# A change to a kernel

A Trainium2 kernel in raw Bass. Each change is traced through the code before it is run; then its result is given, and at the end why.

## The inputs

From the reference program:

~~~python
kernel_name = 'mk_vit_tower_cls_d1_tok_img512_r4_086c2f'
~~~

The reference program's inputs, by name, type and shape:

~~~text
x: float32 [64, 2, 104, 104]
cls_tok: float32 [1, 1, 128]
L0_tok_gamma: float32 [10, 104, 104]
L0_tok_beta: float32 [10, 104, 104]
L0_tok_W: float32 [128, 10, 8, 8]
L0_tok_b: float32 [128]
L0_attn_Wq: float32 [128, 128]
L0_attn_Wk: float32 [128, 128]
L0_attn_Wv: float32 [128, 128]
L0_attn_memory0: float32 [128, 128]
L0_ffn_W: float32 [7, 160, 160]
L0_ffn_b: float32 [7, 160]
~~~

## The kernel

This version passes the check below. Parts that the changes do not touch are left out, as marked.

~~~python
from contextlib import ExitStack
import concourse.bass as bass
from concourse import mybir
F32 = mybir.dt.float32
F32R = mybir.dt.float32r
ALU = mybir.AluOpType
ACT = mybir.ActivationFunctionType
AX = mybir.AxisListType
P = 128
B = 64
E = 128
S = 104
HALF = 4
N = S // (2 * HALF)
PATCHES = N * N
SHIFTS = 5
LR = 0.01
LN_EPS = 1e-5
TOK_EPS = 1e-7
PIXELS = 2 * SHIFTS * S * S
TILES = (PATCHES + 1) // 2
PER_GROUP = 4
GROUPS = (TILES + PER_GROUP - 1) // PER_GROUP
TOKENS = 2 * PER_GROUP
COLS = TOKENS * B
EARLY = 7
LEAD = 2
START = -LEAD * PER_GROUP
CONV_END = 71
ROW_SLOTS = 4
ROW = (N + N + 1) * B
RING = 2 * N
G_SLOTS = 10
VALUE_SLOTS = 6
STATE_SLOTS = 4
H_SLOTS = 4
H2_SLOTS = 4
OUT_SLOTS = 3
PRODUCTS = 3
TERM_ROWS = PRODUCTS * TOKENS * 2
STAT_CHUNKS = [(0, 28), (28, 24), (52, 12), (64, 16), (80, 12), (92, 12)]
STATS = [(0, 4, "mid", 3), (100, 4, "mid", 3), (0, 4, "edge", 2), (100, 4, "edge", 2),
         (4, 48, "edge", 3), (52, 48, "edge", 3)] + [(4 * q, 4, "mid", 5) for q in range(1, 25)]
WQ, WK, WV, MEM, IDENT, SAME, BIAS, OWN = range(8)
def tokens_of(g):
    return range(TOKENS * g, min(TOKENS * g + TOKENS, PATCHES))
def tiles_of(g):
    return range(PER_GROUP * g, min(PER_GROUP * g + PER_GROUP, TILES))
def pieces(g):
    cuts, out = [tokens_of(g)[0], tokens_of(g)[-1] + 1], []
    cuts[1:1] = [t for t in tokens_of(g)[1:] if t % RING == 0]
    for a, z in zip(cuts, cuts[1:]):
        mid = a + (z - a + 1) // 2 if z - a > 4 else z
        out += [(a, mid - a)] + ([(mid, z - mid)] if mid < z else [])
    return out
def conv_items(g):
    return [(g, s, a, n) for s in range(SHIFTS) for a, n in pieces(g)]
LATE_ITEMS = [item for g in range(EARLY, GROUPS) for item in conv_items(g)]
LATE_COST = [n for _, _, _, n in LATE_ITEMS]
def late_item_step(i):
    share = sum(LATE_COST[:i]) / sum(LATE_COST)
    first = 0.14
    if share < first:
        return START + int(share / first * -START)
    return int((share - first) / (1 - first) * CONV_END)
ITEM_STEPS = [late_item_step(i) for i in range(len(LATE_ITEMS))]
GROUP_STEP = {g: max(st for (gi, _, _, _), st in zip(LATE_ITEMS, ITEM_STEPS) if gi == g) for g in range(EARLY, GROUPS)}
def last_group_of_row(r):
    return (N * r + N - 1) // TOKENS
def scale_step(r, s):
    g = last_group_of_row(r - 2)
    if g < EARLY:
        return START
    return 1 + max(st for (gi, si, _, _), st in zip(LATE_ITEMS, ITEM_STEPS) if gi == g and si == s)
EARLY_ROWS = 5
LATE_SCALES = [(r, s, scale_step(r, s)) for r in range(EARLY_ROWS, N) for s in range(SHIFTS)]
def tower(nc, x_rows, x_windows, first_offsets, gamma, beta, weight, smalls, cls_tok, out, parked):
    with ExitStack() as ctx:
        def sb(name, shape, dtype=F32):
            return ctx.enter_context(nc.sbuf_tensor(name, shape, dtype))
        def pb(name):
            return ctx.enter_context(nc.psum_tensor(name, [P, 512], F32))
        def sem(name):
            return ctx.enter_context(nc.semaphore(name))
# ... lines 85 to 91 left out
        g_t = sb("g_t", [P, G_SLOTS, COLS])
# ... lines 93 to 96 left out
        state = sb("state", [P, STATE_SLOTS, 2, E])
# ... lines 98 to 123 left out
        cls_result = sb("cls_result", [P, E])
# ... lines 125 to 127 left out
        rho = sb("rho", [P, TILES + 1])
# ... lines 129 to 132 left out
        ln2_gain = sb("ln2_gain", [P, TILES + 1])
        ln2_shift = sb("ln2_shift", [P, TILES + 1])
# ... lines 135 to 137 left out
        h2 = [spare[:, (H_SLOTS + i) * width:(H_SLOTS + i + 1) * width] for i in range(H2_SLOTS)]
        result = [spare[:, (H_SLOTS + H2_SLOTS + i) * width:(H_SLOTS + H2_SLOTS + i + 1) * width]
                  for i in range(OUT_SLOTS)]
# ... lines 141 to 144 left out
        out_ps = [pb("out0"), pb("out1")]
# ... lines 146 to 157 left out
        stored = [sem(f"stored{i}") for i in range(OUT_SLOTS)]
        cls_stored = sem("cls_stored")
# ... lines 160 to 202 left out
        state_ready = sem("state_ready")
        out_done = sem("out_done")
        h2_ready = sem("h2_ready")
        ln2_stats_ready = sem("ln2_stats_ready")
        ln2_mv_ready = sem("ln2_mv_ready")
        ln2_var_ready = sem("ln2_var_ready")
        ln2_rstd_ready = sem("ln2_rstd_ready")
        ln2_affine_ready = sem("ln2_affine_ready")
        result_ready = sem("result_ready")
        def tile_no(t):
            return t + 2
        def ln2_cols(g):
            return (0 if g == 0 else tiles_of(g)[0] + 1), tiles_of(g)[-1] + 2
        def wait_scaled(eng, s, a, n):
            last = (a + n - 1) // N
            if a // N == 0:
                eng.wait_ge(scaled_first, s + 1)
            if last > 0:
                eng.wait_ge(scaled_rows, SHIFTS * (last - 1) + s + 1)
        def wait_group(eng, g):
            if g < EARLY:
                eng.wait_ge(g_whole, g + 1)
            else:
                eng.wait_ge(g_ready, g + 1)
        def tile_of(buf, slots, t):
            at = (t % PER_GROUP) * E
            return buf[t // PER_GROUP % slots][:, at:at + E]
        def scale_shift(eng, r, s):
            offsets = (r if s < 3 else r - 1) % ROW_SLOTS
            right = N + (s - 1) % 2
            window = rows[:, r % ROW_SLOTS, 0:N] if s == 0 else rows[:, offsets, right:right + N]
            gains = gam[:, s, r * N:r * N + N].unsqueeze(2).to_broadcast([P, N, B])
            at = r % 2 * N
            return eng.tensor_tensor(scaled[:, s, at:at + N], window, gains, ALU.mult)
        block = ctx.enter_context(nc.Block())
        @block.sync
        def _(sp):
            def load_row(r):
                if r >= ROW_SLOTS:
                    sp.wait_ge(scaled_rows, SHIFTS * (r - 3))
                sp.dma_start(rows[:, r % ROW_SLOTS], x_windows[:, r]).then_inc(row_in[r % ROW_SLOTS], 16)
            def load_images(i):
                row, count = STAT_CHUNKS[i]
                sp.dma_start(images[:, row:row + count], x_rows[:, row:row + count]).then_inc(images_in[i], 16)
            def mix(t):
                sp.wait_ge(vr_ready, tile_no(t))
                if t >= 0:
                    sp.dma_start(mixed[0:B, t % VALUE_SLOTS], values[0:B, t % VALUE_SLOTS]).then_inc(
                        mixed_in[t % VALUE_SLOTS], 16)
                if t + 1 < TILES:
                    after = (t + 1) % VALUE_SLOTS
                    sp.dma_start(mixed[B:P, after], values[B:P, t % VALUE_SLOTS]).then_inc(mixed_in[after], 16)
            def store(g):
                sp.wait_ge(result_ready, g + 1)
                count = len(tiles_of(g))
                block_of = result[g % OUT_SLOTS].rearrange("p (k e) -> p k e", e=E)
                for half in range(2 if count > 1 else 1):
                    sp.dma_start(out[:, bass.ds(1 + TOKENS * g + half, count, 2)],
                                 block_of[half * B:half * B + B, 0:count]).then_inc(stored[g % OUT_SLOTS], 16)
            sp.dma_start(gam[:], gamma).then_inc(gamma_in, 16)
            sp.dma_start(rows[:, ROW_SLOTS - 1, N:2 * N + 1], first_offsets).then_inc(first_offsets_in, 16)
            load_row(0)
            sp.dma_start(wt[:], weight).then_inc(weight_in, 16)
            load_images(0)
            load_row(1)
            sp.dma_start(bet[:], beta).then_inc(beta_in, 16)
            load_images(1)
            load_row(2)
            for i in range(2, len(STAT_CHUNKS)):
                load_images(i)
            sp.wait_ge(scaled_first, SHIFTS)
            load_row(3)
            mix(-1)
            for r in range(4, EARLY_ROWS):
                load_row(r)
            next_row = EARLY_ROWS
            for t in range(START, TILES + 2):
                while next_row < N and (next_row - 3 < EARLY_ROWS or scale_step(next_row - 3, SHIFTS - 1) < t):
                    load_row(next_row)
                    next_row += 1
                if 0 <= t + PER_GROUP < TILES:
                    mix(t + PER_GROUP)
                if t % PER_GROUP == 0 and t // PER_GROUP >= 3:
                    g = t // PER_GROUP - 3
                    if g == 0:
                        sp.wait_ge(result_ready, 1)
                        sp.dma_start(out[:, 0], cls_result[B:P]).then_inc(cls_stored, 16)
                    store(g)
            for g in range((TILES + 1) // PER_GROUP - 2, GROUPS):
                store(g)
            for i in range(OUT_SLOTS):
                total = sum(16 * (2 if len(tiles_of(g)) > 1 else 1) for g in range(GROUPS) if g % OUT_SLOTS == i)
                sp.wait_ge(stored[i], total)
            sp.wait_ge(cls_stored, 16)
        @block.tensor
        def _(pe):
            def conv(item):
                g, s, a, n = item
                if s == 0 and a == tokens_of(g)[0] and g >= 2:
                    pe.wait_ge(g_ready, g - 1)
                wait_scaled(pe, s, a, n)
                at, first = (a - tokens_of(g)[0]) * B, s == 0 and a == tokens_of(g)[0]
                last = pe.matmul(conv_ps[g % 2][:, at:at + n * B], wt[:, s], scaled[:, s, a % RING:a % RING + n],
                                 start=first, stop=(g < EARLY and s == SHIFTS - 1), skip_group_check=True)
                if a + n == tokens_of(g)[-1] + 1:
                    last.then_inc(conv_step, 1)
                    if s == SHIFTS - 1 and g >= EARLY:
                        cols = len(tokens_of(g)) * B
                        pe.matmul(conv_ps[g % 2][:, 0:cols], terms[:, g], own_scales[:, 0:cols], start=False, stop=True,
                                  skip_group_check=True).then_inc(group_done, 1)
            def conv_shifts(g, a, z):
                for item in conv_items(g):
                    if a <= item[1] < z:
                        conv(item)
            def late_conv(t, half):
                share = [i for i, st in enumerate(ITEM_STEPS) if st == t]
                mid = (len(share) + 1) // 2
                for i in share[:mid] if half == 0 else share[mid:]:
                    conv(LATE_ITEMS[i])
            def early(g):
                if g > 0:
                    pe.wait_ge(g_whole, g)
                pe.matmul(terms_ps[:, 0:COLS], terms[:, g], own_scales[:], start=True, stop=True).then_inc(early_terms, 1)
            def turn(g):
                wait_group(pe, g)
                if g > 0:
                    pe.wait_ge(h_ready, g)
                for i in range(len(tiles_of(g))):
                    last = pe.transpose(turn_ps[:, i * E:i * E + E], g_t[:, g % G_SLOTS, i * E:i * E + E], small[:, IDENT])
                last.then_inc(turned, 1)
            def vr(t):
                g, at = t // PER_GROUP, (t % PER_GROUP) * E
                pe.wait_ge(low_ready, g + 1)
                pe.wait_ge(vr_ready, tile_no(t) - 1)
                for i, (x, w) in enumerate(((g_low, w_high), (g_high, w_low), (g_high, w_high))):
                    last = pe.matmul(vr_ps[:, 0:2 * E], x[:, g % 2, at:at + E], w[:], start=(i == 0), stop=(i == 2))
                last.then_inc(vr_done, 1)
            def update(t):
                pe.wait_ge(state_ready, tile_no(t) - 1)
                pe.wait_ge(mixed_in[t % VALUE_SLOTS], 32 * (t // VALUE_SLOTS + 1))
                last = pe.matmul(state_ps[:, 0:E], mixed[:, t % VALUE_SLOTS, 0], mixed[:, t % VALUE_SLOTS, 1],
                                 start=False, stop=False, skip_group_check=True)
                if t < TILES - 1:
                    last = pe.matmul(state_ps[:, E:2 * E], values[:, t % VALUE_SLOTS, 0], values[:, t % VALUE_SLOTS, 1],
                                     start=False, stop=False, skip_group_check=True)
                last.then_inc(state_done, 1)
            def read(t):
                pe.wait_ge(state_ready, tile_no(t))
                if t > 0:
                    pe.wait_ge(h2_ready, tile_no(t - 2))
                at = (t % PER_GROUP) * E
                pe.matmul(out_ps[t % 2][:, 0:2 * E], g_t[:, t // PER_GROUP % G_SLOTS, at:at + E],
                          state[:, t % STATE_SLOTS], start=True, stop=True).then_inc(out_done, 1)
            def step(t):
                g, i = t // PER_GROUP, t % PER_GROUP
                if t >= 0:
                    update(t)
                if i == 0 and g + LEAD < GROUPS:
                    turn(g + LEAD)
                late_conv(t, 0)
                if 0 <= t + PER_GROUP < TILES:
                    vr(t + PER_GROUP)
                if i == 1 and g + LEAD + 1 < EARLY:
                    early(g + LEAD + 1)
                late_conv(t, 1)
                if t >= 0:
                    read(t)
            pe.wait_ge(small_in, 16)
            pe.wait_ge(centered, 3)
            pe.matmul(out_ps[0][:, 0:E], wk_c[:], wq_c[:], start=True, stop=True, skip_group_check=True)
            pe.matmul(out_ps[0][:, E:2 * E], center[:], small[:, WV], start=True, stop=True,
                      skip_group_check=True).then_inc(products_done, 1)
            pe.matmul(state_ps[:, 0:E], wq_c[:], small[:, MEM], start=True, stop=False, skip_group_check=True)
            pe.matmul(state_ps[:, E:2 * E], wq_c[:], small[:, MEM], start=False, stop=False, skip_group_check=True)
            pe.wait_ge(weight_in, 16)
            conv_shifts(0, 0, SHIFTS)
            pe.wait_ge(cls_t_ready, 1)
            pe.wait_ge(w_vr_ready, 2)
            pe.matmul(vr_ps[:, 0:2 * E], cls_t[:], w_vr[:], start=True, stop=True).then_inc(vr_done, 1)
            conv_shifts(1, 0, SHIFTS)
            pe.wait_ge(vr_ready, 1)
            pe.matmul(state_ps[:, E:2 * E], values[:, VALUE_SLOTS - 1, 0], values[:, VALUE_SLOTS - 1, 1], start=False,
                      stop=False, skip_group_check=True).then_inc(state_done, 1)
            pe.wait_ge(gamma_in, 16)
            pe.wait_ge(beta_in, 16)
# ... lines 388 to 401 left out
            pe.matmul(out_ps[1][:, 0:E], cls_t[:], state[:, STATE_SLOTS - 1, 1], start=True,
                      stop=True).then_inc(out_done, 1)
            for g in range(3, EARLY - 1):
                conv_shifts(g, 0, SHIFTS)
            conv_shifts(EARLY - 1, 0, 2)
            pe.wait_ge(sums_ready, 2)
            pe.matmul(out_ps[0][:, 2 * E:2 * E + 2], small[:, SAME], sums[:], start=True,
                      stop=True).then_inc(image_sums_done, 1)
            conv_shifts(EARLY - 1, 2, 4)
            pe.wait_ge(scale_cols_ready, 2)
            pe.matmul(out_ps[0][:, 0:B], scale_cols[:], small[:, IDENT, 0:B], start=True,
                      stop=True).then_inc(scale_rows_done, 1)
            conv_shifts(EARLY - 1, 4, SHIFTS)
            pe.wait_ge(own_scales_ready, 1)
# ... lines 416 to 421 left out
        def _(act):
            def group_out(g):
                cols = len(tokens_of(g)) * B
                if g < EARLY:
                    act.wait_ge(conv_step, SHIFTS * (g + 1))
                else:
                    act.wait_ge(group_done, g - EARLY + 1)
                if g >= G_SLOTS:
                    act.wait_ge(out_done, tile_no(tiles_of(g - G_SLOTS)[-1]))
                act.copy(g_t[:, g % G_SLOTS, 0:cols], conv_ps[g % 2][:, 0:cols]).then_inc(g_ready, 1)
            def high(g):
                wait_group(act, g)
                if g >= 2:
                    act.wait_ge(vr_done, tile_no(tiles_of(g - 2)[-1]))
                cols = len(tiles_of(g)) * E
                act.copy(g_high[:, g % 2, 0:cols], g_t[:, g % G_SLOTS, 0:cols]).then_inc(high_ready, 1)
            def rows_out(g):
                act.wait_ge(turned, g + 1)
                if g >= H_SLOTS:
                    act.wait_ge(h2_ready, tile_no(tiles_of(g - H_SLOTS)[-1]))
                cols = len(tiles_of(g)) * E
                act.activation(h[g % H_SLOTS][:, 0:cols], turn_ps[:, 0:cols], ACT.Identity,
                               scale=moments[:, 4:5]).then_inc(h_ready, 1)
            def values_out(t):
                act.wait_ge(vr_done, tile_no(t))
                act.wait_ge(rho_ready, t // PER_GROUP + 2)
                act.activation(values[:, t % VALUE_SLOTS].rearrange("p a e -> p (a e)"), vr_ps[:, 0:2 * E], ACT.Identity,
                               scale=rho[:, t + 1:t + 2]).then_inc(vr_ready, 1)
            def state_out(t):
                act.wait_ge(state_done, tile_no(t))
                act.copy(state[:, t % STATE_SLOTS].rearrange("p a e -> p (a e)"),
                         state_ps[:, 0:2 * E]).then_inc(state_ready, 1)
            def finish(t):
                g = t // PER_GROUP
                act.wait_ge(ln2_affine_ready, g + 1)
                if t == tiles_of(g)[0] and g >= OUT_SLOTS:
                    act.wait_ge(stored[g % OUT_SLOTS], 32 * (g // OUT_SLOTS))
                last = act.activation(tile_of(result, OUT_SLOTS, t), tile_of(h2, H2_SLOTS, t), ACT.Identity,
                                      scale=ln2_gain[:, t + 1:t + 2], bias=ln2_shift[:, t + 1:t + 2])
                if t == tiles_of(g)[-1]:
                    last.then_inc(result_ready, 1)
            def finish_cls():
                act.wait_ge(ln2_affine_ready, 1)
                act.activation(cls_result[:], cls_h2[:], ACT.Identity, scale=ln2_gain[:, 0:1], bias=ln2_shift[:, 0:1])
            def step(t):
                g, i = t // PER_GROUP, t % PER_GROUP
                if t >= 0:
                    state_out(t)
                if i == 0 and g + LEAD < GROUPS:
                    high(g + LEAD)
                if t < 0 and i == 0:
                    rows_out(g + LEAD)
                if 0 <= t + PER_GROUP < TILES:
                    values_out(t + PER_GROUP)
                if t >= 0 and i == 0 and g + LEAD < GROUPS:
                    rows_out(g + LEAD)
                if i == 1 and g >= 2:
                    for k in tiles_of(g - 2)[:2]:
                        finish(k)
                if i >= 2 and g >= 2:
                    finish(tiles_of(g - 2)[i])
                if t == 2 * PER_GROUP - 1:
                    finish_cls()
                for done, st in GROUP_STEP.items():
                    if st == t:
                        group_out(done)
            act.dma_start(small[:], smalls).then_inc(small_in, 16)
            act.dma_start(cls_col[:], cls_tok.rearrange("(e o) -> e o", o=1)).then_inc(cls_in, 16)
            act.dma_start(cls_h[B:P], cls_tok.partition_broadcast(B)).then_inc(cls_in, 16)
            act.wait_ge(zeros_ready, 1)
            act.copy(terms[:], zeros[:].unsqueeze(1).to_broadcast([P, GROUPS, E])).then_inc(terms_zero, 1)
            act.wait_ge(products_done, 1)
            act.copy(w_vr[:, 0:E], out_ps[0][:, 0:E]).then_inc(w_vr_ready, 1)
            act.mul(w_vr[:, E:2 * E], out_ps[0][:, E:2 * E], LR).then_inc(w_vr_ready, 1)
            act.wait_ge(w_vr_ready, 2)
            act.copy(w_high[:], w_vr[:]).then_inc(w_high_ready, 1)
# ... lines 498 to 500 left out
            act.activation(values[:, VALUE_SLOTS - 1].rearrange("p a e -> p (a e)"), vr_ps[:, 0:2 * E], ACT.Identity,
                           scale=rho[:, 0:1]).then_inc(vr_ready, 1)
            group_out(1)
            act.wait_ge(state_done, 1)
            act.copy(state[:, STATE_SLOTS - 1, 1], state_ps[:, E:2 * E]).then_inc(state_ready, 1)
            for blk, ps in enumerate((turn_ps, terms_ps)):
                count = P if blk == 0 else PATCHES - P
# ... lines 508 to 516 left out
            full = PATCHES // TOKENS
            for prod, part in enumerate((0, 0, 1)):
                at, src = prod * 2 * TOKENS, parked[0:full * TOKENS, :, part].rearrange("(g j) k e -> (j k) g e", j=TOKENS)
                act.dma_start(terms[at:at + 2 * TOKENS, 0:full].bitcast(F32), src).then_inc(terms_in, 16)
                act.dma_start(terms[at:at + 2, full].bitcast(F32), parked[full * TOKENS, :, part]).then_inc(terms_in, 16)
            for g in range(2, EARLY):
                group_out(g)
            for t in range(START, TILES):
                step(t)
            for k in range(tiles_of((TILES - 1) // PER_GROUP - 2)[0], TILES):
                finish(k)
        @block.vector
        def _(dve):
            def whole(g):
                dve.wait_ge(early_terms, g + 1)
                dve.wait_ge(g_ready, g + 1)
                dve.tensor_tensor(g_t[:, g % G_SLOTS], terms_ps[:, 0:COLS], g_t[:, g % G_SLOTS],
                                  ALU.add).then_inc(g_whole, 1)
            def ln1_stats_of(g, tiles, last=False):
                dve.wait_ge(h_ready, g + 1)
                for t in tiles:
                    op = dve.bn_stats(ln1_stats[:, t + 1], tile_of(h, H_SLOTS, t))
                if last:
                    op.then_inc(ln1_stats_ready, 1)
            def ln1_moments(g):
                dve.wait_ge(ln1_stats_ready, g + 2)
                for t in tiles_of(g):
                    last = dve.bn_aggr(ln1_mv[:, t + 1], ln1_stats[:, t + 1])
                last.then_inc(ln1_mv_ready, 1)
            def ln1_variance(g):
                a, z = tiles_of(g)[0] + 1, tiles_of(g)[-1] + 2
                dve.wait_ge(ln1_mv_ready, g + 2)
                dve.tensor_scalar(ln1_var[:, a:z], ln1_mv[:, a:z, 1], powers[:, 7:8], moments[:, 3:4], ALU.add,
                                  ALU.mult).then_inc(ln1_var_ready, 1)
            def add_out(t):
                dve.wait_ge(out_done, tile_no(t))
                if t % PER_GROUP == 0 and t // PER_GROUP >= H2_SLOTS:
                    dve.wait_ge(result_ready, t // PER_GROUP - H2_SLOTS + 1)
                for half in range(2):
                    a = half * B
                    last = dve.scalar_tensor_tensor(tile_of(h2, H2_SLOTS, t)[a:a + B],
                                                    out_ps[t % 2][a:a + B, half * E:half * E + E], rho[a:a + B, t + 1:t + 2],
                                                    tile_of(h, H_SLOTS, t)[a:a + B], ALU.mult, ALU.add)
                last.then_inc(h2_ready, 1)
            def ln2_stats_of(t):
                dve.wait_ge(h2_ready, tile_no(t))
                dve.bn_stats(ln2_stats[:, t + 1], tile_of(h2, H2_SLOTS, t)).then_inc(ln2_stats_ready, 1)
            def ln2_moments(g):
                a, z = ln2_cols(g)
                dve.wait_ge(ln2_stats_ready, z)
                for c in range(a, z):
                    last = dve.bn_aggr(ln2_mv[:, c], ln2_stats[:, c])
                last.then_inc(ln2_mv_ready, 1)
            def ln2_variance(g):
                a, z = ln2_cols(g)
                dve.wait_ge(ln2_mv_ready, g + 1)
                dve.tensor_scalar(ln2_var[:, a:z], ln2_mv[:, a:z, 1], LN_EPS, None, ALU.add).then_inc(ln2_var_ready, 1)
            def ln2_affine(g):
                a, z = ln2_cols(g)
                dve.wait_ge(ln2_rstd_ready, g + 1)
                dve.tensor_scalar(ln2_gain[:, a:z], ln2_rstd[:, a:z], 1.0, None, ALU.add)
                dve.scalar_tensor_tensor(ln2_shift[:, a:z], ln2_mv[:, a:z, 0], -1.0, ln2_rstd[:, a:z], ALU.mult,
                                         ALU.mult).then_inc(ln2_affine_ready, 1)
            def step(t):
                g, i = t // PER_GROUP, t % PER_GROUP
                ahead = g + LEAD
                if i == 2 and ahead < GROUPS and len(tiles_of(ahead)) > 1:
                    ln1_stats_of(ahead, tiles_of(ahead)[3:], last=True)
                if 0 < t <= TILES:
                    add_out(t - 1)
                if 1 < t <= TILES:
                    ln2_stats_of(t - 2)
                if i == 1 and ahead < GROUPS:
                    ln1_stats_of(ahead, tiles_of(ahead)[:3], last=len(tiles_of(ahead)) == 1)
                if i == 1 and g >= 1:
                    ln2_moments(g - 1)
                    ln2_variance(g - 1)
                if i == 2 and ahead < GROUPS:
                    ln1_moments(ahead)
                    ln1_variance(ahead)
                if i == 2 and ahead + 1 < EARLY:
                    whole(ahead + 1)
                if i == 3 and g >= 1:
                    ln2_affine(g - 1)
            dve.memset(zeros[:], 0.0).then_inc(zeros_ready, 1)
            dve.memset(cls_t[:], 0.0).then_inc(cls_padded, 1)
            dve.memset(cls_h[0:B], 0.0)
            dve.memset(cls_h2[0:B], 0.0)
            dve.memset(scale_cols[:], 0.0).then_inc(scale_cols_zero, 1)
            dve.memset(ones[:], 1.0)
            dve.memset(powers[:, 7:8], LN_EPS).then_inc(consts_ready, 1)
            dve.wait_ge(small_in, 16)
            for i, w in enumerate((WQ, WK)):
                dve.bn_stats(w_stats[:, i], small[:, w]).then_inc(weight_stats_done, 1)
            dve.tensor_scalar(center[:], small[:, IDENT], -1.0 / E, None, ALU.add).then_inc(centered, 1)
            dve.wait_ge(weight_stats_done, 2)
            for i in range(2):
# ... lines 614 to 623 left out
            dve.wait_ge(ln1_mv_ready, 1)
            dve.tensor_scalar(ln1_var[:, 0:1], ln1_mv[:, 0, 1:2], LN_EPS, None, ALU.add).then_inc(ln1_var_ready, 1)
            dve.wait_ge(gamma_in, 16)
            dve.wait_ge(row_in[0], 16)
# ... lines 628 to 633 left out
            for i, (row, count) in enumerate(STAT_CHUNKS):
# ... lines 635 to 649 left out
                if i == 3:
                    dve.wait_ge(out_done, 1)
                    dve.scalar_tensor_tensor(cls_h2[B:P], out_ps[1][B:P, 0:E], rho[B:P, 0:1], cls_h[B:P], ALU.mult,
                                             ALU.add).then_inc(h2_ready, 1)
            last_stats.then_inc(stats_step, 1)
            dve.wait_ge(h2_ready, 1)
            dve.bn_stats(ln2_stats[:, 0], cls_h2[:]).then_inc(ln2_stats_ready, 1)
            dve.wait_ge(stats_step, 1)
            dve.tensor_tensor(stat_tmp[:, 0], stats[:, :, 1], stat_w[:, 0], ALU.mult)
            dve.tensor_tensor(stat_tmp[:, 2], stats[:, :, 2], stat_w[:, 1], ALU.mult).then_inc(stats_step, 1)
            dve.wait_ge(stats_step, 2)
            dve.tensor_reduce(sums[:, 0:1], stat_tmp[:, 0], AX.X, ALU.add).then_inc(sums_ready, 1)
            dve.tensor_tensor(stat_tmp[:, 1], stat_tmp[:, 0], stats[:, :, 1], ALU.mult).then_inc(stats_step, 1)
            dve.wait_ge(stats_step, 3)
            dve.tensor_tensor(stat_tmp[:, 0], stat_tmp[:, 1], stat_tmp[:, 2], ALU.add).then_inc(stats_step, 1)
            dve.wait_ge(stats_step, 4)
            dve.tensor_reduce(sums[:, 1:2], stat_tmp[:, 0], AX.X, ALU.add).then_inc(sums_ready, 1)
            dve.wait_ge(image_sums_done, 1)
            dve.tensor_scalar(moments[:, 0:2], out_ps[0][:, 2 * E:2 * E + 2], 1.0 / PIXELS, None,
                              ALU.mult).then_inc(stats_step, 1)
            dve.wait_ge(stats_step, 5)
            dve.tensor_tensor(moments[:, 2:3], moments[:, 0:1], moments[:, 0:1], ALU.mult).then_inc(stats_step, 1)
            dve.wait_ge(stats_step, 6)
            dve.scalar_tensor_tensor(moments[:, 3:4], moments[:, 1:2], TOK_EPS, moments[:, 2:3], ALU.add,
                                     ALU.subtract).then_inc(image_var_ready, 1)
            dve.tensor_scalar(moments[:, 6:7], moments[:, 0:1], -1.0, None, ALU.mult).then_inc(stats_step, 1)
            dve.wait_ge(image_power_ready, 1)
            dve.wait_ge(stats_step, 7)
# ... lines 678 to 684 left out
            dve.wait_ge(scale_parts_step, 2)
            dve.tensor_copy(by_row[:, 1], scale_low[:].unsqueeze(1).to_broadcast([P, TOKENS, 2])).then_inc(
                scale_cols_ready, 2)
            dve.wait_ge(scale_rows_done, 1)
            dve.tensor_tensor(own_scales[:].rearrange("p (j b) -> p j b", b=B),
                              out_ps[0][:, 0:B].unsqueeze(1).to_broadcast([P, TOKENS, B]),
                              small[:, OWN, 0:TOKENS].unsqueeze(2).to_broadcast([P, TOKENS, B]),
                              ALU.mult).then_inc(own_scales_ready, 1)
            whole(0)
            for t in range(START, TILES + 1):
                step(t)
            last = GROUPS - 1
            ln2_stats_of(TILES - 1)
            ln2_moments(last)
            ln2_variance(last)
            ln2_affine(last - 1)
            ln2_affine(last)
        @block.gpsimd
        def _(pool):
            def scale(r, s):
                if s == 0:
                    pool.wait_ge(row_in[r % ROW_SLOTS], 16 * (r // ROW_SLOTS + 1))
                if r >= 2:
                    pool.wait_ge(conv_step, SHIFTS * last_group_of_row(r - 2) + s + 1)
                scale_shift(pool, r, s).then_inc(scaled_rows, 1)
            def low(g):
                pool.wait_ge(high_ready, g + 1)
                cols = len(tiles_of(g)) * E
                pool.tensor_tensor(g_low[:, g % 2, 0:cols], g_t[:, g % G_SLOTS, 0:cols], g_high[:, g % 2, 0:cols],
                                   ALU.subtract).then_inc(low_ready, 1)
            def ln1_power(g):
                a, z = tiles_of(g)[0] + 1, tiles_of(g)[-1] + 2
                pool.wait_ge(ln1_var_ready, g + 2)
                pool.tensor_tensor(rho[:, a:z], ln1_var[:, a:z], powers[:, 0:z - a], ALU.pow).then_inc(rho_ready, 1)
            def ln2_power(g):
                a, z = ln2_cols(g)
                pool.wait_ge(ln2_var_ready, g + 1)
                pool.tensor_tensor(ln2_rstd[:, a:z], ln2_var[:, a:z], powers[:, 0:z - a],
                                   ALU.pow).then_inc(ln2_rstd_ready, 1)
            def step(t):
                g, i = t // PER_GROUP, t % PER_GROUP
                if i == 0 and g + LEAD < GROUPS:
                    low(g + LEAD)
                if i == 2 and g >= 1:
                    ln2_power(g - 1)
                if i == 3 and g + LEAD < GROUPS:
                    ln1_power(g + LEAD)
                for r, s, st in LATE_SCALES:
                    if st == t:
                        scale(r, s)
            pool.memset(powers[:, 0:6], -0.5)
            pool.memset(powers[:, 6:7], 0.5).then_inc(consts_ready, 1)
            for a, z in ((0, 2), (2, 4), (4, 6), (6, len(STATS))):
                _, n_rows, cols, w = STATS[a]
                count = n_rows * (S - 2 * HALF if cols == "mid" else 2 * HALF)
                pool.memset(stat_w[:, 0, 2 * a:2 * z], float(w * count // 2))
                last = pool.memset(stat_w[:, 1, 2 * a:2 * z], float(w))
            last.then_inc(consts_ready, 1)
            pool.wait_ge(consts_ready, 3)
            pool.wait_ge(ln1_var_ready, 1)
            pool.tensor_tensor(rho[:, 0:1], ln1_var[:, 0:1], powers[:, 0:1], ALU.pow).then_inc(rho_ready, 1)
            pool.wait_ge(gamma_in, 16)
            for r in range(1, EARLY_ROWS):
                for s in range(SHIFTS):
                    if r == EARLY_ROWS - 1 and s == 2:
                        pool.wait_ge(image_var_ready, 1)
                        pool.tensor_tensor(moments[:, 4:6], moments[:, 3:4].to_broadcast([P, 2]), powers[:, 5:7],
                                           ALU.pow).then_inc(image_power_ready, 1)
                    scale(r, s)
            for t in range(START, TILES + 1):
                step(t)
            ln2_power(GROUPS - 2)
            ln2_power(GROUPS - 1)
def kernel(x, cls_tok, L0_tok_gamma, L0_tok_beta, L0_tok_W, L0_tok_b, L0_attn_Wq, L0_attn_Wk, L0_attn_Wv,
           L0_attn_memory0, L0_ffn_W, L0_ffn_b):
    import numpy as np
    import concourse.bacc as bacc
    from concourse.bass_utils import run_bass_kernel_spmd
    def windows(a):
        m = a.shape[0]
        a = a.reshape(m, 2, N, 2, HALF, N, 2, HALF)
        return a.transpose(3, 6, 1, 4, 7, 0, 2, 5).reshape(P, m, N, N)
    x, gamma, beta, w = (np.asarray(a) for a in (x, L0_tok_gamma, L0_tok_beta, L0_tok_W))
    patches = windows(x).transpose(0, 2, 3, 1)
    offsets = np.zeros((P, N + 1, N + 1, B), np.float32)
    for a in range(2):
        for b in range(2):
            q, src = 32 * (2 * a + b), 32 * (2 * (1 - a) + (1 - b))
            offsets[q:q + 32, 1 - a:1 - a + N, 1 - b:1 - b + N] = patches[src:src + 32]
    smalls = np.zeros((P, 8, E), np.float32)
    smalls[:, WQ], smalls[:, WK] = np.asarray(L0_attn_Wq), np.asarray(L0_attn_Wk)
    smalls[:, WV], smalls[:, MEM] = np.asarray(L0_attn_Wv).T, np.asarray(L0_attn_memory0).T
    smalls[:, IDENT] = np.eye(P)
    smalls[:, SAME] = np.kron(np.eye(B), np.ones((2, 1)))[:, list(range(B)) * 2]
    smalls[0, BIAS] = np.asarray(L0_tok_b)
    smalls[0:TERM_ROWS, OWN, 0:TOKENS] = np.tile(np.repeat(np.eye(TOKENS), 2, axis=0), (PRODUCTS, 1))
    arrays = {
        "x_rows": x.reshape(P, S, S),
        "x_windows": np.concatenate([patches, offsets[:, 1:]], axis=2),
        "first_offsets": offsets[:, 0],
        "gamma": windows(gamma.reshape(SHIFTS, 2, S, S)).reshape(P, SHIFTS, PATCHES),
        "beta": windows(beta.reshape(SHIFTS, 2, S, S)).reshape(P, SHIFTS, PATCHES),
        "weight": w.reshape(E, SHIFTS, 2, 2, HALF, 2, HALF).transpose(3, 5, 2, 4, 6, 1, 0).reshape(P, SHIFTS, E),
        "smalls": smalls,
        "cls_tok": np.asarray(cls_tok).reshape(E),
    }
    nc = bacc.Bacc("TRN2", target_bir_lowering=False, num_devices=1)
    in_map, args = {}, []
    for name, a in arrays.items():
        in_map[name] = np.ascontiguousarray(a)
        args.append(nc.dram_tensor(name, in_map[name].shape, F32, kind="ExternalInput").ap())
    args.append(nc.dram_tensor("out", (B, PATCHES + 1, E), F32, kind="ExternalOutput").ap())
    args.append(nc.dram_tensor("parked", (PATCHES, 2, 2, E), F32, kind="Internal").ap())
    tower(nc, *args)
    return run_bass_kernel_spmd(nc, [in_map], core_ids=[0]).results[0]["out"]
~~~

## The check

Each version is built for the chip and then run in the instruction-level simulator with its race detector on. The run must end, and the outputs must be finite and agree with the reference within bounds. A version can fail by a data race, a semaphore race, a deadlock, NaN or inf, wrong values, a read of memory that it has not written, or a refusal by the build. The simulator fills memory that was never written with NaN and refuses most reads of bytes that still belong to an earlier tile.

## Change 1, to the kernel above

~~~diff
--- before.py
+++ after.py
@@ -32,9 +32,9 @@
 RING = 2 * N
 G_SLOTS = 10
 VALUE_SLOTS = 6
-STATE_SLOTS = 4
+STATE_SLOTS = 9
 H_SLOTS = 4
-H2_SLOTS = 4
+H2_SLOTS = 3
 OUT_SLOTS = 3
 PRODUCTS = 3
 TERM_ROWS = PRODUCTS * TOKENS * 2
@@ -72,6 +72,24 @@
     if g < EARLY:
         return START
     return 1 + max(st for (gi, si, _, _), st in zip(LATE_ITEMS, ITEM_STEPS) if gi == g and si == s)
+PAIRS_FROM = TILES - 9
+def read_batch(t):
+    if t == TILES - 1:
+        return range(t, t + 1)
+    if t >= PAIRS_FROM:
+        return range(t - 1, t + 1) if (t - PAIRS_FROM) % 2 else range(0)
+    return range(t - PER_GROUP + 1, t + 1) if t % PER_GROUP == PER_GROUP - 1 else range(0)
+def add_step(t):
+    if t == TILES - 1:
+        return t + 1
+    return t + 2 if t >= PAIRS_FROM else t + PER_GROUP
+SECOND_LAST = GROUPS - 2
+def moments_step(g):
+    return add_step(tiles_of(g)[-1]) + 1
+def affine_step(g):
+    return moments_step(g) + (2 if tiles_of(g)[-1] < PAIRS_FROM else 1)
+def finish_step(t):
+    return affine_step(t // PER_GROUP) + (1, 1, 3, 4)[t % PER_GROUP]
 EARLY_ROWS = 5
 LATE_SCALES = [(r, s, scale_step(r, s)) for r in range(EARLY_ROWS, N) for s in range(SHIFTS)]
 def tower(nc, x_rows, x_windows, first_offsets, gamma, beta, weight, smalls, cls_tok, out, parked):
@@ -209,6 +227,7 @@
         ln2_rstd_ready = sem("ln2_rstd_ready")
         ln2_affine_ready = sem("ln2_affine_ready")
         result_ready = sem("result_ready")
+        second_last_ready = sem("second_last_ready")
         def tile_no(t):
             return t + 2
         def ln2_cols(g):
@@ -253,7 +272,10 @@
                     after = (t + 1) % VALUE_SLOTS
                     sp.dma_start(mixed[B:P, after], values[B:P, t % VALUE_SLOTS]).then_inc(mixed_in[after], 16)
             def store(g):
-                sp.wait_ge(result_ready, g + 1)
+                if g == SECOND_LAST:
+                    sp.wait_ge(second_last_ready, 1)
+                else:
+                    sp.wait_ge(result_ready, g + 1 if g < SECOND_LAST else g)
                 count = len(tiles_of(g))
                 block_of = result[g % OUT_SLOTS].rearrange("p (k e) -> p k e", e=E)
                 for half in range(2 if count > 1 else 1):
@@ -282,14 +304,15 @@
                     next_row += 1
                 if 0 <= t + PER_GROUP < TILES:
                     mix(t + PER_GROUP)
-                if t % PER_GROUP == 0 and t // PER_GROUP >= 3:
-                    g = t // PER_GROUP - 3
-                    if g == 0:
-                        sp.wait_ge(result_ready, 1)
-                        sp.dma_start(out[:, 0], cls_result[B:P]).then_inc(cls_stored, 16)
+                for g in range(GROUPS):
+                    if finish_step(tiles_of(g)[-1]) + 1 == t:
+                        if g == 0:
+                            sp.wait_ge(result_ready, 1)
+                            sp.dma_start(out[:, 0], cls_result[B:P]).then_inc(cls_stored, 16)
+                        store(g)
+            for g in range(GROUPS):
+                if finish_step(tiles_of(g)[-1]) + 1 >= TILES + 2:
                     store(g)
-            for g in range((TILES + 1) // PER_GROUP - 2, GROUPS):
-                store(g)
             for i in range(OUT_SLOTS):
                 total = sum(16 * (2 if len(tiles_of(g)) > 1 else 1) for g in range(GROUPS) if g % OUT_SLOTS == i)
                 sp.wait_ge(stored[i], total)
@@ -348,11 +371,14 @@
                 last.then_inc(state_done, 1)
             def read(t):
                 pe.wait_ge(state_ready, tile_no(t))
-                if t > 0:
-                    pe.wait_ge(h2_ready, tile_no(t - 2))
-                at = (t % PER_GROUP) * E
-                pe.matmul(out_ps[t % 2][:, 0:2 * E], g_t[:, t // PER_GROUP % G_SLOTS, at:at + E],
-                          state[:, t % STATE_SLOTS], start=True, stop=True).then_inc(out_done, 1)
+                g, at = t // PER_GROUP, (t % PER_GROUP) * E
+                if at == 0 and g > 0:
+                    pe.wait_ge(h2_ready, tile_no(PER_GROUP * (g - 1) - 1))
+                for half in range(2 if t < TILES - 1 else 1):
+                    a = half * B
+                    last = pe.matmul(out_ps[g % 2][a:a + B, at:at + E], g_t[:, g % G_SLOTS, at + a:at + a + B],
+                                     state[:, t % STATE_SLOTS, half], start=True, stop=True, skip_group_check=True)
+                last.then_inc(out_done, 1)
             def step(t):
                 g, i = t // PER_GROUP, t % PER_GROUP
                 if t >= 0:
@@ -366,7 +392,8 @@
                     early(g + LEAD + 1)
                 late_conv(t, 1)
                 if t >= 0:
-                    read(t)
+                    for k in read_batch(t):
+                        read(k)
             pe.wait_ge(small_in, 16)
             pe.wait_ge(centered, 3)
             pe.matmul(out_ps[0][:, 0:E], wk_c[:], wq_c[:], start=True, stop=True, skip_group_check=True)
@@ -475,13 +502,11 @@
                     values_out(t + PER_GROUP)
                 if t >= 0 and i == 0 and g + LEAD < GROUPS:
                     rows_out(g + LEAD)
-                if i == 1 and g >= 2:
-                    for k in tiles_of(g - 2)[:2]:
+                if t == finish_step(0):
+                    finish_cls()
+                for k in range(TILES):
+                    if finish_step(k) == t and k // PER_GROUP != SECOND_LAST:
                         finish(k)
-                if i >= 2 and g >= 2:
-                    finish(tiles_of(g - 2)[i])
-                if t == 2 * PER_GROUP - 1:
-                    finish_cls()
                 for done, st in GROUP_STEP.items():
                     if st == t:
                         group_out(done)
@@ -523,8 +548,9 @@
                 group_out(g)
             for t in range(START, TILES):
                 step(t)
-            for k in range(tiles_of((TILES - 1) // PER_GROUP - 2)[0], TILES):
-                finish(k)
+            for k in range(TILES):
+                if finish_step(k) >= TILES and k // PER_GROUP != SECOND_LAST:
+                    finish(k)
         @block.vector
         def _(dve):
             def whole(g):
@@ -549,15 +575,12 @@
                 dve.tensor_scalar(ln1_var[:, a:z], ln1_mv[:, a:z, 1], powers[:, 7:8], moments[:, 3:4], ALU.add,
                                   ALU.mult).then_inc(ln1_var_ready, 1)
             def add_out(t):
+                g, at, a = t // PER_GROUP, (t % PER_GROUP) * E, P if t < TILES - 1 else B
                 dve.wait_ge(out_done, tile_no(t))
-                if t % PER_GROUP == 0 and t // PER_GROUP >= H2_SLOTS:
-                    dve.wait_ge(result_ready, t // PER_GROUP - H2_SLOTS + 1)
-                for half in range(2):
-                    a = half * B
-                    last = dve.scalar_tensor_tensor(tile_of(h2, H2_SLOTS, t)[a:a + B],
-                                                    out_ps[t % 2][a:a + B, half * E:half * E + E], rho[a:a + B, t + 1:t + 2],
-                                                    tile_of(h, H_SLOTS, t)[a:a + B], ALU.mult, ALU.add)
-                last.then_inc(h2_ready, 1)
+                if t % PER_GROUP == 0 and g >= H2_SLOTS:
+                    dve.wait_ge(result_ready, g - H2_SLOTS + 1)
+                dve.scalar_tensor_tensor(tile_of(h2, H2_SLOTS, t)[0:a], out_ps[g % 2][0:a, at:at + E], rho[0:a, t + 1:t + 2],
+                                         tile_of(h, H_SLOTS, t)[0:a], ALU.mult, ALU.add).then_inc(h2_ready, 1)
             def ln2_stats_of(t):
                 dve.wait_ge(h2_ready, tile_no(t))
                 dve.bn_stats(ln2_stats[:, t + 1], tile_of(h2, H2_SLOTS, t)).then_inc(ln2_stats_ready, 1)
@@ -582,22 +605,26 @@
                 ahead = g + LEAD
                 if i == 2 and ahead < GROUPS and len(tiles_of(ahead)) > 1:
                     ln1_stats_of(ahead, tiles_of(ahead)[3:], last=True)
-                if 0 < t <= TILES:
-                    add_out(t - 1)
-                if 1 < t <= TILES:
-                    ln2_stats_of(t - 2)
+                for k in range(TILES):
+                    if add_step(k) == t - 1:
+                        ln2_stats_of(k)
+                for k in range(TILES):
+                    if add_step(k) == t:
+                        add_out(k)
                 if i == 1 and ahead < GROUPS:
                     ln1_stats_of(ahead, tiles_of(ahead)[:3], last=len(tiles_of(ahead)) == 1)
-                if i == 1 and g >= 1:
-                    ln2_moments(g - 1)
-                    ln2_variance(g - 1)
+                for k in range(GROUPS):
+                    if moments_step(k) == t:
+                        ln2_moments(k)
+                        ln2_variance(k)
                 if i == 2 and ahead < GROUPS:
                     ln1_moments(ahead)
                     ln1_variance(ahead)
                 if i == 2 and ahead + 1 < EARLY:
                     whole(ahead + 1)
-                if i == 3 and g >= 1:
-                    ln2_affine(g - 1)
+                for k in range(GROUPS):
+                    if affine_step(k) == t:
+                        ln2_affine(k)
             dve.memset(zeros[:], 0.0).then_inc(zeros_ready, 1)
             dve.memset(cls_t[:], 0.0).then_inc(cls_padded, 1)
             dve.memset(cls_h[0:B], 0.0)
@@ -691,14 +718,14 @@
                               small[:, OWN, 0:TOKENS].unsqueeze(2).to_broadcast([P, TOKENS, B]),
                               ALU.mult).then_inc(own_scales_ready, 1)
             whole(0)
-            for t in range(START, TILES + 1):
+            for t in range(START, affine_step(GROUPS - 1) + 1):
                 step(t)
-            last = GROUPS - 1
-            ln2_stats_of(TILES - 1)
-            ln2_moments(last)
-            ln2_variance(last)
-            ln2_affine(last - 1)
-            ln2_affine(last)
+            dve.wait_ge(ln2_affine_ready, SECOND_LAST + 1)
+            dve.wait_ge(stored[SECOND_LAST % OUT_SLOTS], 32 * (SECOND_LAST // OUT_SLOTS))
+            for t in tiles_of(SECOND_LAST):
+                last = dve.tensor_scalar(tile_of(result, OUT_SLOTS, t), tile_of(h2, H2_SLOTS, t), ln2_gain[:, t + 1:t + 2],
+                                         ln2_shift[:, t + 1:t + 2], ALU.mult, ALU.add)
+            last.then_inc(second_last_ready, 1)
         @block.gpsimd
         def _(pool):
             def scale(r, s):
@@ -725,8 +752,9 @@
                 g, i = t // PER_GROUP, t % PER_GROUP
                 if i == 0 and g + LEAD < GROUPS:
                     low(g + LEAD)
-                if i == 2 and g >= 1:
-                    ln2_power(g - 1)
+                for k in range(GROUPS):
+                    if affine_step(k) - 1 == t:
+                        ln2_power(k)
                 if i == 3 and g + LEAD < GROUPS:
                     ln1_power(g + LEAD)
                 for r, s, st in LATE_SCALES:
@@ -751,10 +779,8 @@
                         pool.tensor_tensor(moments[:, 4:6], moments[:, 3:4].to_broadcast([P, 2]), powers[:, 5:7],
                                            ALU.pow).then_inc(image_power_ready, 1)
                     scale(r, s)
-            for t in range(START, TILES + 1):
+            for t in range(START, affine_step(GROUPS - 1)):
                 step(t)
-            ln2_power(GROUPS - 2)
-            ln2_power(GROUPS - 1)
 def kernel(x, cls_tok, L0_tok_gamma, L0_tok_beta, L0_tok_W, L0_tok_b, L0_attn_Wq, L0_attn_Wk, L0_attn_Wv,
            L0_attn_memory0, L0_ffn_W, L0_ffn_b):
     import numpy as np
~~~

### Trace

1. Hunks in order.
   - Constants: STATE_SLOTS 4→9 (`state`), H2_SLOTS 4→3 (`h2`, which moves `result` in `spare`).
   - New helpers: `PAIRS_FROM`, `read_batch`, `add_step`, `moments_step`, `affine_step`, `finish_step`.
   - New semaphore `second_last_ready`; `store` waits on it for group 20.
   - SP store schedule now follows `finish_step`.
   - `read`: writes `out_ps[g % 2]`, columns `at:at+E`, in two 64-partition halves; its `h2_ready` wait happens once per group.
   - PE step: reads issued in batches.
   - ACT: `finish` and `finish_cls` follow `finish_step`, and group 20 is skipped.
   - `add_out`: one DVE instruction over 128 partitions (64 for tile 84).
   - DVE step: stats come before adds, by `add_step`; moments and affine by their own steps.
   - DVE tail: group 20's result is made on DVE.
   - Pool: `ln2_power` at `affine_step - 1`, tail removed.

2. Constants. N = 104 // 8 = 13, PATCHES = 169, TILES = 85, GROUPS = 22. Group 21 is tile 84 alone, with one token. SECOND_LAST = 20 (tiles 80..83). PAIRS_FROM = 85 - 9 = 76.

3. Schedule by hand.
   - `read_batch`: step 3 reads 0..3, step 75 reads 72..75, step 76 reads none, step 77 reads 76,77, step 79 reads 78,79, then 81, 83, and step 84 reads tile 84.
   - `add_step`: tile 0 at 4, 72 at 76, 73 at 77, 74 at 78, 75 at 79. From tile 76 the lag is 2: 76 at 78, 77 at 79, 78 at 80, 79 at 81, 82 at 84, 83 at 85, and 84 at 85.
   - Steps 78 and 79 therefore each hold two adds: 74 and 76, then 75 and 77. The DVE order is 72, 73, 74, 76, 75, 77. It is not tile order.

4. Does the state ring survive batching? `state_out(t)` waits only for `state_done` at tile_no(t), which update(t) raises. PE matmuls start and complete in program order, as the Trainium skill's TensorE page states, so reads issued before update(t) are complete. At step t the oldest unread tile is no older than t-4, and slot t % 9 last held t-9. The class row sits in slot 8 and is read before the loop; tile 8 is the next writer. This closes.

5. New read operands. `g_t[..., at+a:at+a+B]` gives 64 stationary columns, and the output starts at partition 0 or 64, both legal column positions. Tile 84 runs one half with columns 0:64, which is all that group_out(21) writes. Its add covers partitions 0:64 only, so `h2[64:128]` in slot 21 % 3 = 0 keeps the finite older data of tile 72; only half 0 is stored. No unwritten read appears.

6. h2 with three slots. `add_out` of the first tile in g waits `result_ready` ≥ g - 2. For g = 3: affine_step(0) = 10, finishes at 11, 11, 13, 14, and add_out(12) is at step 16. For g = 19: group 16 is added by 71, moments at 72, affine at 74, finishes at 75, 75, 77, 78. add_out(76) at DVE step 78 thus waits for ACT step 78's finish(67), whose affine DVE passed at step 74. ACT step 78 needs PE update(78) and values for 82, whose rho came from Pool step 75. No cycle here.

7. Bank reuse between groups. read of tile 4g waits `h2_ready` ≥ tile_no(4(g-1)-1), so all of group g-2 has been added. For g = 18 that is 69, met by add_out(67) at step 71, against PE step 75. This closes across groups.

8. Is a bank shared within a batch? `add_out(t)` waits only `out_done` ≥ tile_no(t). After read(0) completes, add_out(0) may read `out_ps[0]` columns 0:128 while read(1) writes columns 128:256 of that same bank on the same partitions. Before, tile t+1 went to the other bank. The PSUM page says such a PE write beside a DVE read collides whatever the columns. The bytes are disjoint, and the overlap depends on DVE already waiting there. This stays open as a possible conflict.

9. What do the stats waits need when adds leave tile order? `ln2_stats_of(t)` has `dve.wait_ge(h2_ready, tile_no(t))`, a count of adds. The class row adds 1 and every `add_out` adds 1, so 0..t all added gives t+2. For early tiles: step 5 has stats(0) wait for 2, and add_out(0) at step 4 supplied it.

10. DVE step 79. The first new loop selects `add_step(k) == t - 1 = 78`, which is k = 74 and k = 76. stats(74) waits for 76: the class row and tiles 0..74 make 76 without tile 76, so it passes. stats(76) waits for tile_no(76) = 78. The adds issued through step 78 are tiles 0..74 and tile 76, 76 of them; with the class row the count is 77. The next increments are add_out(75) and add_out(77), in the second loop of this same step 79, after the stats loop. DVE is one in-order queue, so it waits on 78 while the only source of increment 78 lies behind it.

11. Could another engine raise `h2_ready`? The printed increments are the class row's and `add_out`'s, both on DVE. Some DVE preamble lines are left out, but the passing read(1) wait for tile_no(-1) = 1 and stats(0) wait for 2 fit exactly one preamble increment. The wait can never be met.

12. Remaining places. Store counts: group 20 uses slot 2, after groups 2, 5, 8, 11, 14, 17, giving 6 × 32 = 192 = `32 * (20 // 3)`. ACT skips group 20, so result_ready for group 21 is 21, matching `g`. Pool's range ends at affine_step(21) - 1, so its last ln2_power is reached. These agree.

13. Weighing. Step 10's stall holds on every schedule: DVE stops at step 79, group 18's moments never come, and the final stores wait for ever. Step 8's bank overlap could be met earlier in time, but it rests on timing and on bank checking over disjoint columns. The forecast is a deadlock, with a bank conflict as the alternative.

Verdict before the run: it deadlocks (chance of passing: 3 in 100).

### Result

The version failed with a data race.

~~~text
PsumBankConflict: PSUM bank conflict (core 0): DVE READ(out0) and the earlier PE WRITE(out0) both use PSUM bank 5, partitions 0-31, and nothing orders them: the earlier instruction is PE instruction #193 and engine DVE is only synchronized with PE instructions through #188.
Prior Instruction I-775 :  PE Matmult wait:S[state_ready]>=5 out=[dt.float32@out0_set+384:[[512, 64], [1, 128]]] in=[dt.float32@state_set+768:[[2304, 128], [1, 128]], dt.float32@g_t_set+384:[[5120, 128], [1, 64]]] start_tensor_calc=True stop_tensor_calc=True tile_size=(128, 64) tile_position=(0, 0) 
Current Instruction I-3124 : DVE TensorScalarPtr wait:S[out_done]>=2 out=[dt.float32@images_set+2048:[[10816, 128], [1, 128]]] in=[dt.float32@out0_set:[[512, 128], [1, 128]], dt.float32@rho_set+1:[[86, 128], [1, 1]], dt.float32@images_set:[[10816, 128], [1, 128]]] op0=AluOpType.mult reverse0=False op1=AluOpType.add reverse1=False apply_transpose=False is_tensor_scalar_addr=False is_scalar_tensor_tensor=True is_tensor_tensor_scan=False negate_second_output=False  update:S[h2_ready]++1
~~~

## Trying a fix

Step 8's shared bank: `out_done` ≥ 2 reaches PE #188, tile 0, while #193 writes tile 3 (offset 384) into out0. Adds must await their batch; reads of 78 and 82 must await the preceding pair's adds. Step 10's misordered adds need tile order.

~~~diff
--- before.py
+++ after.py
@@ -83,5 +83,7 @@
     if t == TILES - 1:
         return t + 1
-    return t + 2 if t >= PAIRS_FROM else t + PER_GROUP
+    return t + 2 if t >= PAIRS_FROM else min(t + PER_GROUP, PAIRS_FROM + 2)
+def batch_end(t):
+    return next(k for k in range(t, TILES) if t in read_batch(k))
 SECOND_LAST = GROUPS - 2
 def moments_step(g):
@@ -375,4 +377,6 @@
                 if at == 0 and g > 0:
                     pe.wait_ge(h2_ready, tile_no(PER_GROUP * (g - 1) - 1))
+                if t >= PAIRS_FROM and t % PER_GROUP == 2:
+                    pe.wait_ge(h2_ready, tile_no(t - 1))
                 for half in range(2 if t < TILES - 1 else 1):
                     a = half * B
@@ -577,5 +581,5 @@
             def add_out(t):
                 g, at, a = t // PER_GROUP, (t % PER_GROUP) * E, P if t < TILES - 1 else B
-                dve.wait_ge(out_done, tile_no(t))
+                dve.wait_ge(out_done, tile_no(batch_end(t)))
                 if t % PER_GROUP == 0 and g >= H2_SLOTS:
                     dve.wait_ge(result_ready, g - H2_SLOTS + 1)
~~~

Each add now follows every write of its batch, and each later write to that bank follows its adds. Tile 75 is added at step 78, before 76, so `stats(76)` finds count 78. The new waits close no visible cycle: `read(78)` needs `add_out(77)`, whose batch ended at 77. Group 18's moments, power, affine, finishes and store move one step earlier and still fit their loops. The remaining risk is a hidden race from the three h2 slots or the new tail. Chance of passing: 84 in 100.

The patched version passed the check.

The pass confirms the three edits together: adds wait for their batch, `read(78)` and `read(82)` wait for the preceding pair's adds, and tile 75 is added before 76. No run tested one edit alone, and the patched version was not run on a chip. The patch cures the fault. It gives up the overlap of an add with its own batch's later reads and, by keeping one bank per group, of a second pair's reads with the first pair's adds.

## Why change 1 failed

The rule is that a PE write and a DVE read of one bank and quadrant need an order between them, whatever the columns; the checker's message applies it. Before the change, tiles alternated banks through `out_ps[t % 2]`, each had one matmul, and an `h2_ready` wait for tile t-2 came before its bank was reused.

A chip can be harmed: the Trainium skill's PSUM page measures TensorE writes and VectorE reads overlapping in one bank and quadrant as `PSUM_COLLISION`, mostly with wrong read data, at disjoint columns too. Whether these two would overlap in time on a chip is not run.

The trace in hindsight. Step 13 went wrong, after step 8 had found the conflict. Step 8 left it "open as a possible conflict" because overlap "depends on DVE already waiting there", and step 13 doubted "bank checking over disjoint columns". The checker asks for an order, not an overlap, and the PSUM page cited in step 8 had already said that columns do not matter.

Step 13 also ranked by certainty, although it had noted that the conflict could be met earlier. The conflict arises at DVE step 4, the stall only at step 79.

Step 10's recount of the stall holds, but no run showed it. The patched version lacks it: `min(t + PER_GROUP, PAIRS_FROM + 2)` gives tiles 74 and 75 step 78, where the loop adds them before tile 76.

Step 7 was false for g = 20. `read(80)` waits for `tile_no(75)` = 77, a count that the class row, tiles 0 to 74 and tile 76 already reach. `add_out(75)` may therefore still have to read `out_ps[0]` when `read(80)` writes that bank. The wait means that all of group g-2 has been added only where adds run in tile order, as they do in the patched version.

Steps 7 and 8 look between groups and within a batch, and miss the case between two batches of one group. In change 1 `read(78)` and `read(82)` write the bank of the preceding pair with no wait for that pair's adds; the patch adds this wait.

To carry over. When reads of several tiles are batched into one PSUM bank, check that each read by another engine is ordered against every matmul that writes the same bank and quadrant, those of its own batch and of later batches included, and not only after the matmuls of its own tile; disjoint columns give no protection.
